# A change to a kernel

A Trainium2 kernel in Tile for eight cores. Each change is traced through the code before it is run; then its result is given, and at the end why.

## The inputs

From the reference program:

~~~python
kernel_name = 'mk_recurrent_d1_jaxref_r4_0cc78c'
_drawn_inputs = setup_float32
def setup_float32(seed: int=0):
    np.random.seed(seed)
    _w = jnp.asarray
    def _L0_attn_setup():
        import jax, jax.numpy as jnp
        import numpy as np
        B, S, D = (2, 512, 1024)
        NH, NKV = (32, 8)
        HD = D // NH
        NREP = NH // NKV
        SCALE = HD ** (-0.5)
        key = jax.random.key(0)
        kx, kq, kk, kv, ko = jax.random.split(key, 5)
        s = 0.02
        return {'x': jax.random.normal(kx, (B, S, D), dtype=jnp.float32), 'wq': jax.random.normal(kq, (D, NH * HD), dtype=jnp.float32) * s, 'wk': jax.random.normal(kk, (D, NKV * HD), dtype=jnp.float32) * s, 'wv': jax.random.normal(kv, (D, NKV * HD), dtype=jnp.float32) * s, 'wo': jax.random.normal(ko, (NH * HD, D), dtype=jnp.float32) * s}
    _L0_attn_in = _L0_attn_setup()
    def _L0_ffn_setup():
        import jax, jax.numpy as jnp
        import numpy as np
        B, S, D, O, E, R = (2, 1024, 1024, 1024, 8, 16)
        TOP_K = 2
        SCALING = 32.0 / 16.0
        key = jax.random.key(0)
        k = jax.random.split(key, 6)
        x = jax.random.normal(k[0], (B, S, D), dtype=jnp.float32)
        W_base = jax.random.normal(k[1], (O, D), dtype=jnp.float32) * 0.02
        b_base = jax.random.normal(k[2], (O,), dtype=jnp.float32) * 0.02
        W_router = jax.random.normal(k[3], (E, D), dtype=jnp.float32) * 0.01
        lora_A = jax.random.normal(k[4], (E, R, D), dtype=jnp.float32) * (1.0 / np.sqrt(D))
        lora_B = jax.random.normal(k[5], (E, O, R), dtype=jnp.float32) * 0.02
        return {'x': x, 'W_base': W_base, 'b_base': b_base, 'W_router': W_router, 'lora_A': lora_A, 'lora_B': lora_B}
    _L0_ffn_in = _L0_ffn_setup()
    _d = {'L0_attn_x': _L0_attn_in['x'], 'L0_attn_wq': _L0_attn_in['wq'], 'L0_attn_wk': _L0_attn_in['wk'], 'L0_attn_wv': _L0_attn_in['wv'], 'L0_attn_wo': _L0_attn_in['wo'], 'L0_ffn_W_base': _L0_ffn_in['W_base'], 'L0_ffn_b_base': _L0_ffn_in['b_base'], 'L0_ffn_W_router': _L0_ffn_in['W_router'], 'L0_ffn_lora_A': _L0_ffn_in['lora_A'], 'L0_ffn_lora_B': _L0_ffn_in['lora_B']}
    _x0 = _d['L0_attn_x']
    _d['L0_attn_x'] = jax.random.normal(jax.random.fold_in(jax.random.key(0), 1), (2, 2048, 1024), dtype=_x0.dtype)
    del _x0
    return _d
def setup_float32(seed=0):
    import zlib
    import numpy as np
    out = dict(_drawn_inputs(seed))
    spreads = {}
    factors = {'L0_attn_wq': 8.0,
     'L0_attn_wk': 8.0,
     'L0_attn_wv': 3.862,
     'L0_attn_wo': 3.914,
     'L0_ffn_W_base': 4.694,
     'L0_ffn_b_base': 25.433,
     'L0_ffn_W_router': 8.0,
     'L0_ffn_lora_A': 8.0,
     'L0_ffn_lora_B': 8.0}
    for name, (base, spread) in spreads.items():
        noise = np.random.default_rng([zlib.crc32(name.encode()), seed]).standard_normal(out[name].shape)
        drawn = base * np.exp(spread * noise) if base else spread * noise
        out[name] = jnp.asarray(drawn.astype(out[name].dtype))
    for name, factor in factors.items():
        out[name] = (out[name] * factor).astype(out[name].dtype)
    return out
def setup_inputs():
    return {k: jnp.asarray(v).astype(jnp.bfloat16) for k, v in setup_float32(0).items()}
~~~

## The kernel

This version passes the check below.

~~~python
import concourse.bass as bass
import concourse.tile as tile
from concourse import mybir
BF = mybir.dt.bfloat16
F32 = mybir.dt.float32
U32 = mybir.dt.uint32
AF = mybir.ActivationFunctionType
ALU = mybir.AluOpType
AX = mybir.AxisListType
ALL = ("core_a", "core_b", "hbm")
GROUP = [list(range(8))]
SCALE = 32.0 ** -0.5
SHIFT = 70.0 / SCALE
NEG = -1.0e30
def input_shard_spec():
    return {
        "L0_attn_wq": (None, ALL),
        "L0_attn_wk": (None, ALL),
        "L0_attn_wv": (None, ALL),
        "L0_ffn_W_base": (ALL, None),
        "L0_ffn_b_base": (ALL,),
        "L0_ffn_lora_B": (None, ALL, None),
    }
def kernel(tc, ins, outs):
    nc = tc.nc
    x = ins["L0_attn_x"].flatten_outer_dims() if hasattr(ins["L0_attn_x"], "flatten_outer_dims") else ins["L0_attn_x"][:, :, :].flatten_outer_dims()
    out = outs[0]
    pid = nc.sync.partition_id()
    row0 = pid * 128 + (pid // 4) * 1536
    from contextlib import ExitStack
    with ExitStack() as es:
        pool = lambda name, bufs: es.enter_context(tc.sbuf_pool(name=name, bufs=bufs))
        cst = pool("cst", 1)
        big = pool("big", 3)
        wk2 = pool("wk2", 2)
        ft = pool("ft", 5)
        sm = pool("sm", 2)
        ptp = pool("ptp", 6)
        ps_s = es.enter_context(tc.psum_pool(name="ps_s", bufs=2))
        ps_o = es.enter_context(tc.psum_pool(name="ps_o", bufs=1))
        ps_m = es.enter_context(tc.psum_pool(name="ps_m", bufs=2))
        def T(p, shape, dt, name, tag=None):
            return p.tile(shape, dt, name=name, tag=tag or name)
        E = mybir.EngineType
        prologue = ExitStack()
        prologue.enter_context(tc.manual_schedule(engines={E.PE, E.Activation, E.DVE, E.Pool, E.SP}))
        xo = [T(cst, [128, 1024], BF, f"xo{p}") for p in range(4)]
        for p in range(4):
            nc.sync.dma_start(out=xo[p][:], in_=x[bass.ds(row0 + p * 512, 128), :])
        wkv = T(cst, [128, 8, 64], BF, "wkv")
        nc.sync.dma_start(out=wkv[:, :, 0:32], in_=ins["L0_attn_wk"][:, :].rearrange("(k p) c -> p k c", p=128))
        nc.sync.dma_start(out=wkv[:, :, 32:64], in_=ins["L0_attn_wv"][:, :].rearrange("(k p) c -> p k c", p=128))
        wq = T(cst, [128, 8, 128], BF, "wq")
        nc.sync.dma_start(out=wq[:], in_=ins["L0_attn_wq"][:, :].rearrange("(k p) c -> p k c", p=128))
        wb_in = T(wk2, [128, 1024], BF, "wb_in", tag="yo")
        nc.sync.dma_start(out=wb_in[:], in_=ins["L0_ffn_W_base"][:, :])
        lb_in = T(cst, [128, 8, 16], BF, "lb_in")
        nc.sync.dma_start(out=lb_in[:], in_=ins["L0_ffn_lora_B"][:, :, :].rearrange("e o r -> o e r"))
        bcol = T(cst, [128, 1], BF, "bcol")
        nc.sync.dma_start(out=bcol[:], in_=ins["L0_ffn_b_base"][:].rearrange("(o a) -> o a", a=1))
        la_in = T(wk2, [128, 1024], BF, "la_in", tag="yo")
        nc.sync.dma_start(out=la_in[:], in_=ins["L0_ffn_lora_A"][:, :, :].flatten_outer_dims())
        wr_in = T(ft, [8, 1024], BF, "wr_in", tag="f")
        nc.sync.dma_start(out=wr_in[:], in_=ins["L0_ffn_W_router"][:, :])
        wo = T(cst, [128, 8, 1024], BF, "wo")
        def const(shape, dt, name, fill, *sels, eng=None):
            t = T(cst, shape, dt, name)
            (eng or nc.gpsimd).memset(t[:], fill)
            for pattern, cmp, v, base, cm, rows in sels:
                nc.gpsimd.affine_select(out=t[rows, :], in_=t[rows, :], pattern=pattern, compare_op=cmp, fill=v, base=base, channel_multiplier=cm)
            return t
        def zeros(shape, name, eng):
            t = T(cst, shape, BF, name)
            fl = t[:]
            if len(shape) == 3:
                fl = fl.rearrange("p a b -> p (a b)")
            eng.memset(fl.bitcast(U32), 0)
            return t
        full = slice(0, 128)
        ident = const([128, 128], BF, "ident", 0.0, ([[-1, 128]], ALU.not_equal, 1.0, 0, 1, full))
        S9 = [zeros([128, 128], f"S9{p}", nc.vector) for p in range(4)]
        mhalf = const([128, 1], F32, "mhalf", -0.5, eng=nc.vector)
        onesq = const([128, 128], BF, "onesq", 1.0, eng=nc.vector)
        KT = [zeros([128, 4, 128], f"KT{b}", nc.vector) for b in range(2)]
        mbt = [zeros([128, 4, 128], f"mbt{b}", nc.vector) for b in range(2)]
        KA = [T(cst, [128, 2048], BF, f"KA{b}") for b in range(2)]
        for b in range(2):
            nc.gpsimd.memset(KA[b][:].bitcast(U32), 0x3F803F80)
        QA = [[None, None], [None, None]]
        QA[0][0] = zeros([128, 2048], "QA00", nc.gpsimd)
        V = [T(cst, [128, 16, 34], BF, f"V{b}") for b in range(2)]
        xT = [T(cst, [128, 9, 128], BF, f"xT{p}") for p in range(4)]
        RS = [T(cst, [128, 2], F32, f"RS{p}") for p in range(4)]
        def own(p):
            pt = T(ps_m, [128, 8, 128], BF, "ptr", tag="m")
            for k in range(8):
                nc.tensor.transpose(pt[:, k, :], xo[p][:, 128 * k:128 * k + 128], ident[:])
            nc.scalar.copy(xT[p][:, 0:8, :], pt[:])
            st = T(sm, [128, 2, 6], F32, "st")
            for h in range(2):
                nc.vector.bn_stats(st[:, h, :], xo[p][:, 512 * h:512 * h + 512])
            mv = T(sm, [128, 2], F32, "mv")
            nc.vector.bn_aggr(mv[:], st[:])
            vals = T(sm, [128, 3], F32, "vals")
            ve = T(sm, [128, 1], F32, "ve")
            nc.vector.tensor_scalar(ve[:], mv[:, 1:2], 1e-5, None, op0=ALU.add)
            nc.gpsimd.tensor_tensor(vals[:, 1:2], ve[:], mhalf[:], op=ALU.pow)
            nc.vector.tensor_copy(vals[:, 0:1], mv[:, 0:1])
            s9 = S9[p]
            nc.vector.tensor_copy(s9[:, 6:7], vals[:, 0:1])
            nc.vector.tensor_tensor(vals[:, 2:3], ve[:], vals[:, 1:2], op=ALU.mult)
            nc.vector.tensor_copy(s9[:, 0:3], vals[:])
            nc.vector.tensor_tensor(s9[:, 3:6], vals[:], s9[:, 0:3], op=ALU.subtract)
            pt = T(ps_m, [128, 128], BF, "ptr1", tag="m")
            nc.tensor.transpose(pt[:], s9[:], ident[:])
            nc.vector.tensor_copy(xT[p][:, 8, :], pt[:])
            nc.vector.tensor_copy(RS[p][:, 0:1], vals[:, 1:2])
            nc.vector.tensor_scalar(RS[p][:, 1:2], vals[:, 1:2], 0.5, None, op0=ALU.mult)
        def gather(dst, src, between=None):
            with tc.collective(replica_groups=GROUP, shared_outs=[dst[:]], sems=1) as cc:
                (s,) = cc.sems
                inc = cc.remote_dma_broadcast_einops(dst[:].rearrange("p r k t -> p r (k t)"), src[:].rearrange("p k t -> p (k t)"), remote_sem=s, repeat="R p f -> S p R f")
                if between is not None:
                    between()
                cc.wait_inc(s, inc, acquire=[dst[:]])
        xall = [T(big, [128, 8, 9, 128], BF, f"xa{p}", tag="big") for p in range(3)]
        C = {}
        w9 = T(cst, [128, 192], BF, "w9")
        wbT = T(cst, [128, 10, 128], BF, "wbT")
        def sum_columns(src, n, name):
            o9 = T(cst, [n, 128], BF, name)
            nc.vector.memset(o9[:].bitcast(U32), 0)
            cs = T(sm, [n, 1], F32, name + "s")
            junk = T(ft, [128, 1024], BF, "junk", tag="f")
            nc.scalar.activation(junk[0:n, :], src, AF.Copy, scale=-1.0, accum_out=cs[:])
            nc.vector.tensor_copy(o9[:, 0:1], cs[:])
            nc.vector.tensor_copy(o9[:, 3:4], cs[:])
            nc.vector.tensor_tensor(o9[:, 6:7], cs[:], o9[:, 0:1], op=ALU.subtract)
            return o9
        def weight_sums():
            pc = T(ps_m, [128, 192], F32, "pc", tag="m")
            for k in range(8):
                nc.tensor.matmul(pc[:, 128:192], onesq[:], wkv[:, k, :], start=(k == 0), stop=(k == 7))
            for k in range(8):
                nc.tensor.matmul(pc[:, 0:128], onesq[:], wq[:, k, :], start=(k == 0), stop=(k == 7))
            chi = T(cst, [128, 192], BF, "chi")
            nc.vector.tensor_copy(chi[:], pc[:])
            clo = T(cst, [128, 192], F32, "clo")
            nc.vector.tensor_tensor(clo[:], pc[:], chi[:], op=ALU.subtract)
            nc.vector.tensor_scalar(clo[:], clo[:], C["cB"][:], None, op0=ALU.mult)
            nc.vector.scalar_tensor_tensor(w9[:], chi[:], C["cA"][:], clo[:], op0=ALU.mult, op1=ALU.add)
        def base_weights():
            pt = T(ps_m, [128, 8, 128], BF, "ptr", tag="m")
            for k in range(8):
                nc.tensor.transpose(pt[:, k, :], wb_in[:, 128 * k:128 * k + 128], ident[:])
            nc.scalar.copy(wbT[:, 0:8, :], pt[:])
            o9 = sum_columns(wb_in[:], 128, "wb9")
            nc.vector.tensor_copy(o9[:, 2:3], bcol[:])
            nc.vector.tensor_copy(o9[:, 5:6], bcol[:])
            pt = T(ps_m, [128, 2, 128], BF, "ptr2", tag="m")
            nc.tensor.transpose(pt[:, 0, :], lb_in[:].rearrange("o e r -> o (e r)"), ident[:])
            nc.tensor.transpose(pt[:, 1, :], o9[:], ident[:])
            nc.vector.tensor_copy(wbT[:, 8:10, :], pt[:])
        def between():
            C["cA"] = const([128, 1], F32, "cA", 0.0, ([[0, 1]], ALU.not_equal, -1.0, 0, 1, full), ([[0, 1]], ALU.not_equal, -1.0, -3, 1, full))
            C["cB"] = const([128, 1], F32, "cB", 0.0, ([[0, 1]], ALU.not_equal, -1.0, -6, 1, full))
            C["sel"] = const([128, 128], BF, "sel", 0.0, ([[0, 128]], ALU.not_equal, 1.0, -1, 1, full), ([[0, 128]], ALU.not_equal, 1.0, -4, 1, full))
            own(1)
            QA[0][1] = zeros([128, 2048], "QA01", nc.gpsimd)
            weight_sums()
            own(2)
            g0, g1 = slice(0, 64), slice(64, 128)
            C["cmask"] = const([128, 128], F32, "cmask", 0.0, ([[-1, 128]], ALU.is_ge, NEG, 0, 1, full))
            C["MA"] = const([128, 128], BF, "MA", 1.0, *[([[1, 128]], ALU.is_ge, 0.0, -1, -2, g) for g in (g0, g1)])
            C["MB"] = const([128, 128], BF, "MB", -30000.0, *[([[-1, 128]], ALU.is_ge, 0.0, 0, 2, g) for g in (g0, g1)])
            base_weights()
            own(3)
            C["dmask"] = const([128, 128], BF, "dmask", 3.0e38, ([[1, 128]], ALU.is_ge, 0.0, 0, -1, full))
            C["zero"] = const([128, 128], BF, "zero", 0.0)
            for b in range(2):
                nc.gpsimd.memset(V[b][:, :, 32:34], 2.0)
            for pr in range(2):
                QA[1][pr] = zeros([128, 2048], f"QA1{pr}", nc.gpsimd)
            C["flag"] = const([128, 16], F32, "flag", 1.0)
            iota8 = T(cst, [128, 8], F32, "iota8")
            nc.gpsimd.iota(iota8[:], pattern=[[1, 8]], base=0, channel_multiplier=0, allow_small_or_imprecise_dtypes=True)
            C["iota8"] = iota8
        own(0)
        gather(xall[0], xT[0], between)
        sel, cA, cB, cmask, MA, MB, dmask, zero, flag, iota8 = (C[n] for n in ("sel", "cA", "cB", "cmask", "MA", "MB", "dmask", "zero", "flag", "iota8"))
        wball = T(cst, [128, 8, 10, 128], BF, "wball")
        laT = T(cst, [128, 9, 136], BF, "laT")
        def lora_weights():
            pt = T(ps_m, [128, 8, 128], BF, "ptr", tag="m")
            for k in range(8):
                nc.tensor.transpose(pt[:, k, :], la_in[:, 128 * k:128 * k + 128], ident[:])
            nc.vector.tensor_copy(laT[:, 0:8, 0:128], pt[:])
            la9 = sum_columns(la_in[:], 128, "la9")
            wr9 = sum_columns(wr_in[:], 8, "wr9")
            yield 2
            pt = T(ps_m, [128, 8, 8], BF, "ptr8", tag="m")
            for k in range(8):
                nc.tensor.transpose(pt[:, k, :], wr_in[:, 128 * k:128 * k + 128], ident[0:8, 0:8])
            nc.vector.tensor_copy(laT[:, 0:8, 128:136], pt[:])
            yield 1
            pt = T(ps_m, [128, 136], BF, "ptr3", tag="m")
            nc.tensor.transpose(pt[:, 0:128], la9[:], ident[:])
            nc.tensor.transpose(pt[:, 128:136], wr9[:], ident[0:8, 0:8])
            nc.vector.tensor_copy(laT[:, 8, :], pt[:])
            yield 1
        QS = {}
        RB = {}
        KVS = {}
        def project_kv(p):
            xa = xall[p]
            c = slice(512 * p, 512 * p + 512)
            cp = nc.scalar.copy if p == 0 else nc.vector.tensor_copy
            rb = [None, None]
            for b in range(2):
                prs = T(ps_m, [128, 512], F32, "prs", tag="m")
                nc.tensor.matmul(prs[:], sel[:], xa[:, 4 * b:4 * b + 4, 8, :], start=True, stop=True)
                rb[b] = T(ft, [128, 512], F32, f"rb{b}", tag="f")
                cp(rb[b][:], prs[:])
                RB[b, p] = rb[b]
            yield 2
            pkv = T(ps_m, [128, 512], F32, "pkv", tag="m")
            for k in range(9):
                for b in range(2):
                    nc.tensor.matmul(pkv[64 * b:64 * b + 64, :], wkv[:, k, :] if k < 8 else w9[:, 128:192], xa[:, 4 * b:4 * b + 4, k, :], start=(k == 0), stop=(k == 8))
                if k % 3 == 2:
                    yield 3
            kvs = T(wk2, [128, 512], BF, "kvs")
            for b in range(2):
                r = slice(64 * b, 64 * b + 64)
                nc.vector.tensor_tensor(kvs[r, :], pkv[r, :], rb[b][r, :], op=ALU.mult)
            for b in range(2):
                kr = slice(64 * b, 64 * b + 32)
                if p == 0:
                    for g in range(4):
                        nc.vector.tensor_copy(KT[b][32 * g:32 * g + 32, g, :], kvs[kr, 0:128])
                nc.vector.tensor_copy(KA[b][0:32, c], kvs[kr, :])
                nc.vector.tensor_copy(KA[b][64:96, c], kvs[kr, :])
            KVS[p] = kvs
        def project_v(p):
            kvs = KVS[p]
            pv = T(ps_m, [128, 4, 4, 32], BF, "pvt", tag="m")
            for j in range(4):
                nc.tensor.transpose(pv[:, j, :, :].rearrange("t a d -> t (a d)"), kvs[:, 128 * j:128 * j + 128], ident[:])
            for bb in range(2):
                nc.vector.tensor_copy(V[bb][:, 4 * p:4 * p + 4, 0:32], pv[:, :, 2 * bb + 1, :])
            yield 1
        def project_q(p, b):
            xa = xall[p]
            c = slice(512 * p, 512 * p + 512)
            cp = nc.scalar.copy if p == 0 else nc.vector.tensor_copy
            pq = T(ps_m, [128, 512], F32, "pq", tag="m")
            for k in range(9):
                nc.tensor.matmul(pq[:], wq[:, k, :] if k < 8 else w9[:, 0:128], xa[:, 4 * b:4 * b + 4, k, :], start=(k == 0), stop=(k == 8))
                if k % 3 == 2 and k < 8:
                    yield 3
            qs = T(wk2, [128, 512], BF, f"qs{b}")
            nc.vector.tensor_tensor(qs[:], pq[:], RB[b, p][:], op=ALU.mult)
            QS[b, p] = qs
            for h in range(4):
                cp(QA[b][h // 2][64 * (h % 2):64 * (h % 2) + 32, c], qs[32 * h:32 * h + 32, :])
            yield 3
        def standin(p, b):
            qs = QS[b, p]
            c = slice(512 * p, 512 * p + 512)
            mx = T(sm, [128, 4, 4], F32, "mx")
            for i in range(4):
                ps = T(ps_m, [128, 4, 128], F32, "psx", tag="m")
                nc.tensor.matmul(ps[:], qs[:, 128 * i:128 * i + 128], KT[b][:], start=True, stop=True)
                if p == 0 and i == 0:
                    tmp = T(ft, [128, 4, 128], F32, "tmpm", tag="f")
                    nc.vector.tensor_tensor(tmp[:], ps[:], cmask[:].rearrange("p (o q) -> p o q", o=1).to_broadcast([128, 4, 128]), op=ALU.add)
                    nc.vector.tensor_reduce(mx[:, i, :], tmp[:], axis=AX.X, op=ALU.max)
                else:
                    nc.vector.tensor_reduce(mx[:, i, :], ps[:], axis=AX.X, op=ALU.max)
                yield 1
            mb = mbt[b]
            nc.vector.tensor_scalar(mb[:].rearrange("p i (h z) -> p i h z", h=4)[:, :, :, 0], mx[:], SHIFT, -1.0, op0=ALU.add, op1=ALU.mult)
            pm = T(ps_m, [128, 512], BF, "pm", tag="m")
            for i in range(4):
                nc.tensor.transpose(pm[:, 128 * i:128 * i + 128], mb[:, i, :], ident[:])
            for h in range(4):
                r = 64 * (h % 2) + 32
                cp = nc.scalar.copy if p == 0 and h % 2 else nc.vector.tensor_copy
                cp(QA[b][h // 2][r:r + 1, c], pm[32 * h:32 * h + 1, :])
            yield 1
        attT = {}
        acc = {}
        PT = {}
        def units_of(p, b):
            us = []
            for kb in range(4 * p):
                for pr in range(2):
                    us.append([(kb, pr, 0, 0)])
            d = 4 * p
            us += [[(d, pr, 0, 0)] for pr in range(2)]
            us += [[(d + 3, pr, 384, 0), (d + 1, pr, 128, 128)] for pr in range(2)]
            us += [[(d + 2, 0, 256, 0), (d + 2, 1, 256, 256)]]
            return us
        def scores(p, b, unit):
            pS = T(ps_s, [128, 2, 512], F32, "pS")
            P = T(ptp, [128, 2, 512], BF, "P")
            diag = []
            for kb, pr, off, at in unit:
                n = 512 - off
                mask = p == 0 and kb == 0
                for g in range(2):
                    r = slice(64 * g, 64 * g + 64)
                    nc.tensor.matmul(pS[:, g, at:at + n], KA[b][r, 128 * kb:128 * kb + 128], QA[b][pr][r, 512 * p + off:512 * p + 512], start=True, stop=not mask, tile_position=(64 * g, 0))
                if mask:
                    for g in range(2):
                        r = slice(64 * g, 64 * g + 64)
                        nc.tensor.matmul(pS[:, g, 0:128], MA[r, :], MB[r, :], start=False, stop=True, tile_position=(64 * g, 0))
                if kb >= 4 * p:
                    diag.append(at)
                for g in range(2):
                    PT[p, b, kb, 2 * pr + g] = (P, g, at - off)
            nc.scalar.activation(P[:], pS[:], AF.Exp, scale=SCALE)
            if diag:
                n = len(diag)
                st = diag[1] - diag[0] if n == 2 else 128
                v = P[:].rearrange("p g (c q) -> p g c q", q=st)[:, :, 0:n, 0:128]
                nc.vector.tensor_tensor(v, v, dmask[:].rearrange("p (a c q) -> p a c q", a=1, c=1).to_broadcast([128, 2, n, 128]), op=ALU.min)
        def values(p, b, unit):
            if unit[0][0] == 0 and unit[0][1] == 0:
                if b == 0:
                    attT[p] = T(wk2, [128, 2, 512], BF, "attT")
                acc[0] = T(ps_o, [128, 2, 4, 33], F32, "po")
                acc[1] = T(ps_o, [128, 2, 4, 33], F32, "pl")
                for t in range(2):
                    nc.tensor.matmul(acc[t][:].rearrange("p i h d -> p (i h d)"), zero[:], wq[:].rearrange("p k c -> p (k c)")[:, 0:264], start=True, stop=False)
            d = 4 * p
            for kb, pr, off, at in unit:
                for i in range(off // 128, 4):
                    for h in (2 * pr, 2 * pr + 1):
                        P, g, sh = PT[p, b, kb, h]
                        c = sh + 128 * i
                        nc.tensor.matmul(acc[i // 2][:, i % 2, h, :], P[:, g, c:c + 128], V[b][:, kb, 0:33], start=False, stop=(h == 3 and ((kb == d + 1 and i == 1) or (kb == d + 2 and i == 3))))
            if unit[0][0] == d + 2:
                normalise(p, b)
        def normalise(p, b):
            rl = T(sm, [128, 4, 4, 1], F32, "rl")
            at = T(wk2, [128, 4, 4, 32], BF, "at")
            for i in range(2):
                sl = slice(2 * i, 2 * i + 2)
                nc.vector.reciprocal(rl[:, sl], acc[i][:, :, :, 32:33])
                nc.vector.tensor_tensor(at[:, sl], acc[i][:, :, :, 0:32], rl[:, sl].to_broadcast([128, 2, 4, 32]), op=ALU.mult)
            nc.vector.tensor_tensor(flag[:], flag[:], rl[:].rearrange("p a b c -> p (a b c)"), op=ALU.min)
            pa = T(ps_m, [128, 512], BF, "pa", tag="m")
            for i in range(4):
                nc.tensor.transpose(pa[:, 128 * i:128 * i + 128], at[:, i, :, :].rearrange("p h d -> p (h d)"), ident[:])
            nc.vector.tensor_copy(attT[p][:, b, :], pa[:])
        G = [T(cst, [128, 1024], BF, f"G{p}") for p in range(4)]
        def gate(p):
            pr_ = T(ps_m, [128, 136], F32, "prt", tag="m")
            for k in range(9):
                nc.tensor.matmul(pr_[:], xT[p][:, k, :], laT[:, k, :], start=(k == 0), stop=(k == 8))
            yield 3
            lg = T(sm, [128, 8], F32, "lg")
            nc.vector.tensor_scalar(lg[:], pr_[:, 128:136], RS[p][:, 0:1], None, op0=ALU.mult)
            m8 = T(sm, [128, 8], F32, "m8")
            i8 = T(sm, [128, 8], U32, "i8")
            nc.vector.max_with_indices(m8[:], i8[:], lg[:])
            fi = T(sm, [128, 2], F32, "fi")
            nc.vector.tensor_copy(fi[:], i8[:, 0:2])
            e1 = T(sm, [128, 8], F32, "e1")
            nc.vector.tensor_scalar(e1[:], iota8[:], fi[:, 0:1], None, op0=ALU.is_equal)
            e2 = T(sm, [128, 8], F32, "e2")
            nc.vector.tensor_scalar(e2[:], iota8[:], fi[:, 1:2], None, op0=ALU.is_equal)
            d = T(sm, [128, 1], F32, "d")
            nc.vector.tensor_tensor(d[:], m8[:, 0:1], m8[:, 1:2], op=ALU.subtract)
            th = T(sm, [128, 1], F32, "th")
            nc.scalar.activation(th[:], d[:], AF.Tanh, scale=0.5)
            w1 = T(sm, [128, 2], F32, "w1")
            nc.vector.tensor_scalar(w1[:, 0:1], th[:], 1.0, None, op0=ALU.add)
            nc.vector.tensor_scalar(w1[:, 1:2], th[:], -1.0, 1.0, op0=ALU.mult, op1=ALU.add)
            nc.vector.tensor_scalar(e1[:], e1[:], w1[:, 0:1], None, op0=ALU.mult)
            wt = T(sm, [128, 8], F32, "wt")
            nc.vector.scalar_tensor_tensor(wt[:], e2[:], w1[:, 1:2], e1[:], op0=ALU.mult, op1=ALU.add)
            hw = T(sm, [128, 8, 16], BF, "hw")
            nc.vector.tensor_tensor(hw[:], pr_[:, 0:128].rearrange("p (e r) -> p e r", e=8), wt[:].rearrange("p (e o) -> p e o", o=1).to_broadcast([128, 8, 16]), op=ALU.mult)
            pfs = []
            hT = T(sm, [128, 128], BF, "hT")
            for n in range(2):
                pf = T(ps_m, [128, 512], F32, "pf", tag="m")
                for k in range(8):
                    nc.tensor.matmul(pf[:], xT[p][:, k, :], wball[:, 4 * n:4 * n + 4, k, :], start=(k == 0), stop=False)
                    if k % 3 == 2:
                        yield 3
                if n == 0:
                    pth = T(ps_m, [128, 128], BF, "pth", tag="m")
                    nc.tensor.transpose(pth[:], hw[:].rearrange("p e r -> p (e r)"), ident[:])
                    nc.vector.tensor_copy(hT[:], pth[:])
                nc.tensor.matmul(pf[:], xT[p][:, 8, :], wball[:, 4 * n:4 * n + 4, 9, :], start=False, stop=False)
                nc.tensor.matmul(pf[:], hT[:], wball[:, 4 * n:4 * n + 4, 8, :], start=False, stop=True)
                tt = T(ft, [128, 512], F32, "tt", tag="f")
                nc.scalar.activation(tt[:], pf[:], AF.Tanh, scale=RS[p][:, 1:2])
                nc.vector.scalar_tensor_tensor(G[p][:, 512 * n:512 * n + 512], tt[:], 1.0, pf[:], op0=ALU.add, op1=ALU.mult)
                yield 4
        AR = {}
        def exchange(p):
            ar = T(wk2, [128, 8, 128], BF, "ar")
            AR[p] = ar
            with tc.collective(replica_groups=GROUP, shared_outs=[ar[:]], sems=1) as cc:
                (s,) = cc.sems
                inc = cc.remote_dma_broadcast_einops(ar[:], attT[p][:].rearrange("p b (j t) -> p (b j) t", t=128), remote_sem=s, rearrange="R p S f -> S p R f")
                cc.wait_inc(s, inc, acquire=[ar[:]])
        def finish(p):
            ar = AR[p]
            yo = T(wk2, [128, 1024], BF, "yo")
            for n in range(2):
                sl = slice(512 * n, 512 * n + 512)
                pp = T(ps_m, [128, 512], F32, "pp", tag="m")
                for k in range(8):
                    nc.tensor.matmul(pp[:], ar[:, k, :], wo[:, k, sl], start=(k == 0), stop=(k == 7))
                    if k % 3 == 2:
                        yield 3
                y = T(ft, [128, 512], F32, "y", tag="f")
                nc.vector.scalar_tensor_tensor(y[:], pp[:], RS[p][:, 0:1], G[p][:, sl], op0=ALU.mult, op1=ALU.mult)
                nc.vector.tensor_tensor(yo[:, sl], y[:], xo[p][:, sl], op=ALU.add)
                yield 2
            oa = T(big, [128, 8, 1024], BF, f"oa{p}", tag="big")
            with tc.collective(replica_groups=GROUP, shared_outs=[oa[:]], sems=1) as cc:
                (s,) = cc.sems
                inc = cc.remote_dma_broadcast_einops(oa[:], yo[:], remote_sem=s, repeat="R p f -> S p R f")
                cc.wait_inc(s, inc, acquire=[oa[:]])
            for b in range(2):
                nc.sync.dma_start(out=out[b, 512 * p:512 * p + 512, :].rearrange("(j t) o -> t j o", t=128), in_=oa[:, 4 * b:4 * b + 4, :])
        def load_wo():
            nc.vector.tensor_copy(wo[:, 0, 0:1], QS[1, 1][:, 0:1])
            nc.scalar.dma_start(out=wo[:], in_=ins["L0_attn_wo"][:, :].rearrange("(k p) c -> p k c", p=128))
            yield 0
        def run(*gens):
            for g in gens:
                for _ in g:
                    pass
        def piece(p):
            return [project_kv(p), project_v(p), project_q(p, 0), standin(p, 0)], [project_q(p, 1), standin(p, 1)]
        run(project_kv(0), project_q(0, 0), standin(0, 0), project_v(0))
        prologue.close()
        es.enter_context(tc.manual_schedule(engines={E.PE, E.Activation}))
        gather(xall[1], xT[1])
        gather(xall[2], xT[2])
        gather(wball, wbT)
        queue = []
        def add(deadline, *gens):
            for g in gens:
                queue.append((deadline, g))
        def step(budget):
            while queue and budget > 0:
                c = next(queue[0][1], None)
                if c is None:
                    queue.pop(0)
                else:
                    budget -= c
            return budget
        units = [(p, b, u) for p in range(4) for b in range(2) for u in units_of(p, b)]
        LAG = 4
        def pv(i):
            p, b, u = units[i]
            values(p, b, u)
            if b == 1 and u[0][0] == 4 * p + 2:
                exchange(p)
                if p == 0:
                    xall.append(T(big, [128, 8, 9, 128], BF, "xa3", tag="big"))
                    gather(xall[3], xT[3])
        add((0, 1), project_q(0, 1), standin(0, 1))
        a, b_ = piece(1)
        add((1, 0), *a)
        add((1, 1), *b_)
        a, b_ = piece(2)
        plan = {1: [((2, 0), a), ((2, 1), b_), ((2, 1), [lora_weights(), load_wo(), gate(0), gate(1)])]}
        a, b_ = piece(3)
        plan[2] = [((3, 0), a), ((3, 1), b_), ((3, 1), [gate(2), finish(0), gate(3)])]
        plan[3] = [((9, 9), [finish(1), finish(2)])]
        rate = {0: 3.0, 1: 3.0, 2: 2.4, 3: 1.0}
        carry = 0.0
        N = len(units)
        for i in range(0, N, 2):
            for j in (i, i + 1):
                p, b, u = units[j]
                if j == 0 or (p, b) != units[j - 1][:2]:
                    while queue and queue[0][0] <= (p, b):
                        run(queue.pop(0)[1])
                    if b == 0:
                        for dl, gens in plan.get(p, []):
                            add(dl, *gens)
                scores(p, b, u)
            for j in (i - LAG, i + 1 - LAG):
                if j >= 0:
                    pv(j)
            carry = min(step(carry + 2 * rate[p]), 4.0)
        for i in range(N - LAG, N):
            pv(i)
        while queue:
            run(queue.pop(0)[1])
        run(finish(3))
~~~

## The check

Each version is built for the chip and then run in the instruction-level simulator with its race detector on. The run must end, and the outputs must be finite and agree with the reference within bounds. A version can fail by a data race, a semaphore race, a deadlock, NaN or inf, wrong values, a read of memory that it has not written, or a refusal by the build. The simulator fills memory that was never written with NaN and refuses most reads of bytes that still belong to an earlier tile. Tile gives a tile its slot at its first write; tiles of one tag take their slots in the order in which the code first writes them, while other ready work may be reordered; a deadlock over slots is found when the kernel is built.

## Change 1, to the kernel above

~~~diff
--- before.py
+++ after.py
@@ -12,6 +12,7 @@
 SCALE = 32.0 ** -0.5
 SHIFT = 70.0 / SCALE
 NEG = -1.0e30
+WARM = 8
 def input_shard_spec():
     return {
         "L0_attn_wq": (None, ALL),
@@ -91,34 +92,42 @@
         V = [T(cst, [128, 16, 34], BF, f"V{b}") for b in range(2)]
         xT = [T(cst, [128, 9, 128], BF, f"xT{p}") for p in range(4)]
         RS = [T(cst, [128, 2], F32, f"RS{p}") for p in range(4)]
-        def own(p):
+        VAL, VE, STT = {}, {}, {}
+        def own_t(p):
             pt = T(ps_m, [128, 8, 128], BF, "ptr", tag="m")
             for k in range(8):
                 nc.tensor.transpose(pt[:, k, :], xo[p][:, 128 * k:128 * k + 128], ident[:])
             nc.scalar.copy(xT[p][:, 0:8, :], pt[:])
-            st = T(sm, [128, 2, 6], F32, "st")
-            for h in range(2):
-                nc.vector.bn_stats(st[:, h, :], xo[p][:, 512 * h:512 * h + 512])
+        def stat_half(p, h):
+            if h == 0:
+                STT[p] = T(sm, [128, 2, 6], F32, "st")
+            nc.vector.bn_stats(STT[p][:, h, :], xo[p][:, 512 * h:512 * h + 512])
+        def stat_pow(p):
             mv = T(sm, [128, 2], F32, "mv")
-            nc.vector.bn_aggr(mv[:], st[:])
-            vals = T(sm, [128, 3], F32, "vals")
-            ve = T(sm, [128, 1], F32, "ve")
+            nc.vector.bn_aggr(mv[:], STT[p][:])
+            vals = T(cst, [128, 3], F32, f"vals{p}")
+            ve = T(cst, [128, 1], F32, f"ve{p}")
             nc.vector.tensor_scalar(ve[:], mv[:, 1:2], 1e-5, None, op0=ALU.add)
             nc.gpsimd.tensor_tensor(vals[:, 1:2], ve[:], mhalf[:], op=ALU.pow)
             nc.vector.tensor_copy(vals[:, 0:1], mv[:, 0:1])
-            s9 = S9[p]
-            nc.vector.tensor_copy(s9[:, 6:7], vals[:, 0:1])
-            nc.vector.tensor_tensor(vals[:, 2:3], ve[:], vals[:, 1:2], op=ALU.mult)
+            nc.vector.tensor_copy(S9[p][:, 6:7], vals[:, 0:1])
+            VAL[p], VE[p] = vals, ve
+        def stat_rows(p):
+            vals, s9 = VAL[p], S9[p]
+            nc.vector.tensor_tensor(vals[:, 2:3], VE[p][:], vals[:, 1:2], op=ALU.mult)
             nc.vector.tensor_copy(s9[:, 0:3], vals[:])
             nc.vector.tensor_tensor(s9[:, 3:6], vals[:], s9[:, 0:3], op=ALU.subtract)
             pt = T(ps_m, [128, 128], BF, "ptr1", tag="m")
             nc.tensor.transpose(pt[:], s9[:], ident[:])
             nc.vector.tensor_copy(xT[p][:, 8, :], pt[:])
-            nc.vector.tensor_copy(RS[p][:, 0:1], vals[:, 1:2])
-            nc.vector.tensor_scalar(RS[p][:, 1:2], vals[:, 1:2], 0.5, None, op0=ALU.mult)
-        def gather(dst, src, between=None):
+        def stat_rs(p):
+            nc.vector.tensor_copy(RS[p][:, 0:1], VAL[p][:, 1:2])
+            nc.vector.tensor_scalar(RS[p][:, 1:2], VAL[p][:, 1:2], 0.5, None, op0=ALU.mult)
+        def gather(dst, src, before=None, between=None):
             with tc.collective(replica_groups=GROUP, shared_outs=[dst[:]], sems=1) as cc:
                 (s,) = cc.sems
+                if before is not None:
+                    before()
                 inc = cc.remote_dma_broadcast_einops(dst[:].rearrange("p r k t -> p r (k t)"), src[:].rearrange("p k t -> p (k t)"), remote_sem=s, repeat="R p f -> S p R f")
                 if between is not None:
                     between()
@@ -161,20 +170,40 @@
             nc.tensor.transpose(pt[:, 0, :], lb_in[:].rearrange("o e r -> o (e r)"), ident[:])
             nc.tensor.transpose(pt[:, 1, :], o9[:], ident[:])
             nc.vector.tensor_copy(wbT[:, 8:10, :], pt[:])
+        def before():
+            own_t(0)
+            stat_half(0, 0)
+            stat_half(0, 1)
+            stat_pow(0)
+            stat_half(1, 0)
+            stat_rows(0)
         def between():
+            own_t(1)
+            stat_half(1, 1)
+            stat_pow(1)
+            stat_half(2, 0)
+            stat_half(2, 1)
+            stat_pow(2)
+            stat_rows(1)
             C["cA"] = const([128, 1], F32, "cA", 0.0, ([[0, 1]], ALU.not_equal, -1.0, 0, 1, full), ([[0, 1]], ALU.not_equal, -1.0, -3, 1, full))
             C["cB"] = const([128, 1], F32, "cB", 0.0, ([[0, 1]], ALU.not_equal, -1.0, -6, 1, full))
             C["sel"] = const([128, 128], BF, "sel", 0.0, ([[0, 128]], ALU.not_equal, 1.0, -1, 1, full), ([[0, 128]], ALU.not_equal, 1.0, -4, 1, full))
-            own(1)
+            stat_half(3, 0)
+            stat_half(3, 1)
+            stat_pow(3)
+            own_t(2)
+            weight_sums()
+            stat_rows(2)
             QA[0][1] = zeros([128, 2048], "QA01", nc.gpsimd)
-            weight_sums()
-            own(2)
+            own_t(3)
+            stat_rows(3)
+            C["cmask"] = const([128, 128], F32, "cmask", 0.0, ([[-1, 128]], ALU.is_ge, NEG, 0, 1, full))
+            base_weights()
+            for p in range(4):
+                stat_rs(p)
             g0, g1 = slice(0, 64), slice(64, 128)
-            C["cmask"] = const([128, 128], F32, "cmask", 0.0, ([[-1, 128]], ALU.is_ge, NEG, 0, 1, full))
             C["MA"] = const([128, 128], BF, "MA", 1.0, *[([[1, 128]], ALU.is_ge, 0.0, -1, -2, g) for g in (g0, g1)])
             C["MB"] = const([128, 128], BF, "MB", -30000.0, *[([[-1, 128]], ALU.is_ge, 0.0, 0, 2, g) for g in (g0, g1)])
-            base_weights()
-            own(3)
             C["dmask"] = const([128, 128], BF, "dmask", 3.0e38, ([[1, 128]], ALU.is_ge, 0.0, 0, -1, full))
             C["zero"] = const([128, 128], BF, "zero", 0.0)
             for b in range(2):
@@ -185,8 +214,10 @@
             iota8 = T(cst, [128, 8], F32, "iota8")
             nc.gpsimd.iota(iota8[:], pattern=[[1, 8]], base=0, channel_multiplier=0, allow_small_or_imprecise_dtypes=True)
             C["iota8"] = iota8
-        own(0)
-        gather(xall[0], xT[0], between)
+            warm = T(ps_m, [128, 512], F32, "warm", tag="m")
+            for _ in range(WARM):
+                nc.tensor.matmul(warm[:], ident[:], KA[0][:, 0:512], start=True, stop=True)
+        gather(xall[0], xT[0], before, between)
         sel, cA, cB, cmask, MA, MB, dmask, zero, flag, iota8 = (C[n] for n in ("sel", "cA", "cB", "cmask", "MA", "MB", "dmask", "zero", "flag", "iota8"))
         wball = T(cst, [128, 8, 10, 128], BF, "wball")
         laT = T(cst, [128, 9, 136], BF, "laT")
@@ -222,13 +253,13 @@
                 rb[b] = T(ft, [128, 512], F32, f"rb{b}", tag="f")
                 cp(rb[b][:], prs[:])
                 RB[b, p] = rb[b]
-            yield 2
+            yield 2, False, False
             pkv = T(ps_m, [128, 512], F32, "pkv", tag="m")
             for k in range(9):
                 for b in range(2):
                     nc.tensor.matmul(pkv[64 * b:64 * b + 64, :], wkv[:, k, :] if k < 8 else w9[:, 128:192], xa[:, 4 * b:4 * b + 4, k, :], start=(k == 0), stop=(k == 8))
                 if k % 3 == 2:
-                    yield 3
+                    yield 3, False, k < 8
             kvs = T(wk2, [128, 512], BF, "kvs")
             for b in range(2):
                 r = slice(64 * b, 64 * b + 64)
@@ -241,6 +272,7 @@
                 nc.vector.tensor_copy(KA[b][0:32, c], kvs[kr, :])
                 nc.vector.tensor_copy(KA[b][64:96, c], kvs[kr, :])
             KVS[p] = kvs
+            yield 0, True, False
         def project_v(p):
             kvs = KVS[p]
             pv = T(ps_m, [128, 4, 4, 32], BF, "pvt", tag="m")
@@ -248,7 +280,7 @@
                 nc.tensor.transpose(pv[:, j, :, :].rearrange("t a d -> t (a d)"), kvs[:, 128 * j:128 * j + 128], ident[:])
             for bb in range(2):
                 nc.vector.tensor_copy(V[bb][:, 4 * p:4 * p + 4, 0:32], pv[:, :, 2 * bb + 1, :])
-            yield 1
+            yield 1, False
         def project_q(p, b):
             xa = xall[p]
             c = slice(512 * p, 512 * p + 512)
@@ -257,13 +289,13 @@
             for k in range(9):
                 nc.tensor.matmul(pq[:], wq[:, k, :] if k < 8 else w9[:, 0:128], xa[:, 4 * b:4 * b + 4, k, :], start=(k == 0), stop=(k == 8))
                 if k % 3 == 2 and k < 8:
-                    yield 3
+                    yield 3, False, True
             qs = T(wk2, [128, 512], BF, f"qs{b}")
             nc.vector.tensor_tensor(qs[:], pq[:], RB[b, p][:], op=ALU.mult)
             QS[b, p] = qs
             for h in range(4):
                 cp(QA[b][h // 2][64 * (h % 2):64 * (h % 2) + 32, c], qs[32 * h:32 * h + 32, :])
-            yield 3
+            yield 3, True
         def standin(p, b):
             qs = QS[b, p]
             c = slice(512 * p, 512 * p + 512)
@@ -277,7 +309,8 @@
                     nc.vector.tensor_reduce(mx[:, i, :], tmp[:], axis=AX.X, op=ALU.max)
                 else:
                     nc.vector.tensor_reduce(mx[:, i, :], ps[:], axis=AX.X, op=ALU.max)
-                yield 1
+                if i % 2:
+                    yield 2, True
             mb = mbt[b]
             nc.vector.tensor_scalar(mb[:].rearrange("p i (h z) -> p i h z", h=4)[:, :, :, 0], mx[:], SHIFT, -1.0, op0=ALU.add, op1=ALU.mult)
             pm = T(ps_m, [128, 512], BF, "pm", tag="m")
@@ -287,7 +320,7 @@
                 r = 64 * (h % 2) + 32
                 cp = nc.scalar.copy if p == 0 and h % 2 else nc.vector.tensor_copy
                 cp(QA[b][h // 2][r:r + 1, c], pm[32 * h:32 * h + 1, :])
-            yield 1
+            yield 1, True
         attT = {}
         acc = {}
         PT = {}
@@ -340,8 +373,7 @@
                         P, g, sh = PT[p, b, kb, h]
                         c = sh + 128 * i
                         nc.tensor.matmul(acc[i // 2][:, i % 2, h, :], P[:, g, c:c + 128], V[b][:, kb, 0:33], start=False, stop=(h == 3 and ((kb == d + 1 and i == 1) or (kb == d + 2 and i == 3))))
-            if unit[0][0] == d + 2:
-                normalise(p, b)
+        AT = {}
         def normalise(p, b):
             rl = T(sm, [128, 4, 4, 1], F32, "rl")
             at = T(wk2, [128, 4, 4, 32], BF, "at")
@@ -350,6 +382,9 @@
                 nc.vector.reciprocal(rl[:, sl], acc[i][:, :, :, 32:33])
                 nc.vector.tensor_tensor(at[:, sl], acc[i][:, :, :, 0:32], rl[:, sl].to_broadcast([128, 2, 4, 32]), op=ALU.mult)
             nc.vector.tensor_tensor(flag[:], flag[:], rl[:].rearrange("p a b c -> p (a b c)"), op=ALU.min)
+            AT[p, b] = at
+        def to_features(p, b):
+            at = AT[p, b]
             pa = T(ps_m, [128, 512], BF, "pa", tag="m")
             for i in range(4):
                 nc.tensor.transpose(pa[:, 128 * i:128 * i + 128], at[:, i, :, :].rearrange("p h d -> p (h d)"), ident[:])
@@ -359,7 +394,7 @@
             pr_ = T(ps_m, [128, 136], F32, "prt", tag="m")
             for k in range(9):
                 nc.tensor.matmul(pr_[:], xT[p][:, k, :], laT[:, k, :], start=(k == 0), stop=(k == 8))
-            yield 3
+            yield 3, False
             lg = T(sm, [128, 8], F32, "lg")
             nc.vector.tensor_scalar(lg[:], pr_[:, 128:136], RS[p][:, 0:1], None, op0=ALU.mult)
             m8 = T(sm, [128, 8], F32, "m8")
@@ -383,24 +418,24 @@
             nc.vector.scalar_tensor_tensor(wt[:], e2[:], w1[:, 1:2], e1[:], op0=ALU.mult, op1=ALU.add)
             hw = T(sm, [128, 8, 16], BF, "hw")
             nc.vector.tensor_tensor(hw[:], pr_[:, 0:128].rearrange("p (e r) -> p e r", e=8), wt[:].rearrange("p (e o) -> p e o", o=1).to_broadcast([128, 8, 16]), op=ALU.mult)
-            pfs = []
+            yield 0, True, False
             hT = T(sm, [128, 128], BF, "hT")
+            pth = T(ps_m, [128, 128], BF, "pth", tag="m")
+            nc.tensor.transpose(pth[:], hw[:].rearrange("p e r -> p (e r)"), ident[:])
+            nc.vector.tensor_copy(hT[:], pth[:])
             for n in range(2):
                 pf = T(ps_m, [128, 512], F32, "pf", tag="m")
+                ws = wball[:, 4 * n:4 * n + 4]
                 for k in range(8):
-                    nc.tensor.matmul(pf[:], xT[p][:, k, :], wball[:, 4 * n:4 * n + 4, k, :], start=(k == 0), stop=False)
+                    nc.tensor.matmul(pf[:], xT[p][:, k, :], ws[:, :, k, :], start=(k == 0), stop=False)
                     if k % 3 == 2:
-                        yield 3
-                if n == 0:
-                    pth = T(ps_m, [128, 128], BF, "pth", tag="m")
-                    nc.tensor.transpose(pth[:], hw[:].rearrange("p e r -> p (e r)"), ident[:])
-                    nc.vector.tensor_copy(hT[:], pth[:])
-                nc.tensor.matmul(pf[:], xT[p][:, 8, :], wball[:, 4 * n:4 * n + 4, 9, :], start=False, stop=False)
-                nc.tensor.matmul(pf[:], hT[:], wball[:, 4 * n:4 * n + 4, 8, :], start=False, stop=True)
+                        yield 3, False, True
+                nc.tensor.matmul(pf[:], xT[p][:, 8, :], ws[:, :, 9, :], start=False, stop=False)
+                nc.tensor.matmul(pf[:], hT[:], ws[:, :, 8, :], start=False, stop=True)
                 tt = T(ft, [128, 512], F32, "tt", tag="f")
                 nc.scalar.activation(tt[:], pf[:], AF.Tanh, scale=RS[p][:, 1:2])
                 nc.vector.scalar_tensor_tensor(G[p][:, 512 * n:512 * n + 512], tt[:], 1.0, pf[:], op0=ALU.add, op1=ALU.mult)
-                yield 4
+                yield 4, False
         AR = {}
         def exchange(p):
             ar = T(wk2, [128, 8, 128], BF, "ar")
@@ -418,11 +453,11 @@
                 for k in range(8):
                     nc.tensor.matmul(pp[:], ar[:, k, :], wo[:, k, sl], start=(k == 0), stop=(k == 7))
                     if k % 3 == 2:
-                        yield 3
+                        yield 3, False, True
                 y = T(ft, [128, 512], F32, "y", tag="f")
                 nc.vector.scalar_tensor_tensor(y[:], pp[:], RS[p][:, 0:1], G[p][:, sl], op0=ALU.mult, op1=ALU.mult)
                 nc.vector.tensor_tensor(yo[:, sl], y[:], xo[p][:, sl], op=ALU.add)
-                yield 2
+                yield 2, False
             oa = T(big, [128, 8, 1024], BF, f"oa{p}", tag="big")
             with tc.collective(replica_groups=GROUP, shared_outs=[oa[:]], sems=1) as cc:
                 (s,) = cc.sems
@@ -431,9 +466,9 @@
             for b in range(2):
                 nc.sync.dma_start(out=out[b, 512 * p:512 * p + 512, :].rearrange("(j t) o -> t j o", t=128), in_=oa[:, 4 * b:4 * b + 4, :])
         def load_wo():
-            nc.vector.tensor_copy(wo[:, 0, 0:1], QS[1, 1][:, 0:1])
+            nc.vector.tensor_copy(wo[:, 0, 0:1], QS[0, 1][:, 0:1])
             nc.scalar.dma_start(out=wo[:], in_=ins["L0_attn_wo"][:, :].rearrange("(k p) c -> p k c", p=128))
-            yield 0
+            yield 0, False
         def run(*gens):
             for g in gens:
                 for _ in g:
@@ -446,56 +481,98 @@
         gather(xall[1], xT[1])
         gather(xall[2], xT[2])
         gather(wball, wbT)
-        queue = []
-        def add(deadline, *gens):
+        queues = {0: [], 1: []}
+        resume = {0: 0, 1: 0}
+        spent = {0: 0.0, 1: 0.0}
+        state = {"open": None, "carry": 0.0}
+        def add(q, when, *gens):
             for g in gens:
-                queue.append((deadline, g))
-        def step(budget):
-            while queue and budget > 0:
-                c = next(queue[0][1], None)
-                if c is None:
-                    queue.pop(0)
-                else:
-                    budget -= c
-            return budget
+                queues[q].append((when, g))
+        def advance(q, now):
+            while queues[q]:
+                r = next(queues[q][0][1], None)
+                if r is not None:
+                    r = tuple(r) + (False,) * (3 - len(r)) if isinstance(r, tuple) else (r, False, False)
+                    state["open"] = q if r[2] else None
+                    if r[1]:
+                        resume[q] = now + 1
+                    spent[q] += r[0]
+                    return r[0]
+                queues[q].pop(0)
+            return None
+        def ready(q, now):
+            return bool(queues[q]) and resume[q] <= now and (q == 0 or queues[q][0][0] <= now)
+        def close(now):
+            while state["open"] is not None:
+                advance(state["open"], now)
+        def fill(now, budget, share):
+            want = budget + state["carry"]
+            while want > 0:
+                q = state["open"]
+                if q is None:
+                    can = [c for c in (0, 1) if ready(c, now)]
+                    if not can:
+                        break
+                    q = min(can, key=lambda c: spent[c] / max(share if c == 0 else 1 - share, 0.01))
+                r = advance(q, now)
+                if r is None:
+                    continue
+                want -= r
+            state["carry"] = min(want, 4.0)
+        def flush(now, when):
+            while queues[0] and queues[0][0][0] <= when:
+                close(now)
+                advance(0, now)
         units = [(p, b, u) for p in range(4) for b in range(2) for u in units_of(p, b)]
+        N = len(units)
+        start = {}
+        for i, (p, b, u) in enumerate(units):
+            start.setdefault((p, b), i)
         LAG = 4
+        later = []
         def pv(i):
             p, b, u = units[i]
             values(p, b, u)
-            if b == 1 and u[0][0] == 4 * p + 2:
-                exchange(p)
-                if p == 0:
-                    xall.append(T(big, [128, 8, 9, 128], BF, "xa3", tag="big"))
-                    gather(xall[3], xT[3])
-        add((0, 1), project_q(0, 1), standin(0, 1))
-        a, b_ = piece(1)
-        add((1, 0), *a)
-        add((1, 1), *b_)
-        a, b_ = piece(2)
-        plan = {1: [((2, 0), a), ((2, 1), b_), ((2, 1), [lora_weights(), load_wo(), gate(0), gate(1)])]}
-        a, b_ = piece(3)
-        plan[2] = [((3, 0), a), ((3, 1), b_), ((3, 1), [gate(2), finish(0), gate(3)])]
-        plan[3] = [((9, 9), [finish(1), finish(2)])]
-        rate = {0: 3.0, 1: 3.0, 2: 2.4, 3: 1.0}
-        carry = 0.0
-        N = len(units)
+            if u[0][0] == 4 * p + 2:
+                normalise(p, b)
+                later.append((p, b))
+        def settle():
+            while later:
+                p, b = later.pop(0)
+                to_features(p, b)
+                if b == 1:
+                    exchange(p)
+                    if p == 0:
+                        xall.append(T(big, [128, 8, 9, 128], BF, "xa3", tag="big"))
+                        gather(xall[3], xT[3])
+        add(0, start[0, 1], project_q(0, 1), standin(0, 1))
+        for p in range(1, 4):
+            a, b_ = piece(p)
+            add(0, start[p, 0], *a)
+            add(0, start[p, 1], *b_)
+        add(1, start[1, 0], lora_weights())
+        add(1, start[1, 0] + 6, load_wo(), gate(0), gate(1))
+        add(1, start[2, 0] + 10, finish(0), gate(2), gate(3))
+        add(1, start[3, 0] + 10, finish(1))
+        add(1, start[3, 0] + 16, finish(2))
+        rate = {0: (12.0, 1.0), 1: (6.5, 0.6), 2: (5.4, 0.45), 3: (3.0, 0.0)}
         for i in range(0, N, 2):
             for j in (i, i + 1):
                 p, b, u = units[j]
-                if j == 0 or (p, b) != units[j - 1][:2]:
-                    while queue and queue[0][0] <= (p, b):
-                        run(queue.pop(0)[1])
-                    if b == 0:
-                        for dl, gens in plan.get(p, []):
-                            add(dl, *gens)
+                if start[p, b] == j:
+                    flush(i, j)
                 scores(p, b, u)
-            for j in (i - LAG, i + 1 - LAG):
-                if j >= 0:
-                    pv(j)
-            carry = min(step(carry + 2 * rate[p]), 4.0)
+            settle()
+            if i >= LAG:
+                pv(i - LAG)
+            fill(i, *rate[p])
+            if i >= LAG:
+                pv(i + 1 - LAG)
         for i in range(N - LAG, N):
             pv(i)
-        while queue:
-            run(queue.pop(0)[1])
+            if i % 2 and state["open"] is None:
+                settle()
+        while queues[1]:
+            advance(1, N)
+        settle()
         run(finish(3))
~~~

### Trace

1. Hunks in order.
 - `WARM = 8` is new.
 - `own` becomes `own_t`, `stat_half`, `stat_pow`, `stat_rows`, `stat_rs`. `vals`/`ve` move from `sm` to `cst`, one per p.
 - `gather` gains `before`, called inside the collective.
 - `between` is reordered, and eight `warm` matmuls (tag "m") are added.
 - Generators yield (cost, pause, open). `gate` moves `pth` ahead of `pf`.
 - `normalise` is split from `to_features`, which writes `pa` (tag "m").
 - `load_wo` reads `QS[0, 1]`.
 - Two queues with `open`, `resume`, `carry` replace one. `settle` holds the transposes and the exchanges.

2. Statistics: who writes before the first read? `stat_pow(p)` writes `vals[:, 1:2]` on Pool and `vals[:, 0:1]` on DVE. `stat_rows` writes `vals[:, 2:3]` before `s9[:, 0:3]` reads all three. S9 column 6 is written in `stat_pow`, columns 0:6 in `stat_rows`, and the rest are zeroed. Tag "st" has 2 slots: `STT[2]` comes after `stat_pow(1)` and `STT[3]` after `stat_pow(2)`, so readers of the older tile already stand earlier. Each `VAL[p]` has its own tile, which closes overwriting.

3. Prologue order, with all engines in code order. `before` gives xT[0][0:8] by `own_t(0)` and xT[0][8] by `stat_rows(0)`, ahead of the broadcast that reads xT[0]. In `between`, `cA` and `cB` precede `weight_sums`; pow(1) and pow(2) precede those selects on Pool, and their DVE inputs precede too. Every wait points backward in code order, so no cycle forms. `stat_rs` is first used in `gate`. RS is complete by then.

4. The `warm` tile: 512 fp32 is 2 KiB, one bank. `ident` and `KA[0][:, 0:512]` are both bf16, and KA was memset across all 128 partitions. Each matmul has start=True, and nobody reads the result. The tile frees after its last matmul. The later write to KA[0][0:32] is an ordinary tracked write after read. PSUM stays 4 + 2 + 2 = 8 banks. In SBUF, eight small tiles replace four `sm` slots: about 128 bytes at 32-byte padding.

5. Unit indices: (p,b) starts at 0, 5, 10, 23, 36, 57, 78, 107, and N = 136. Last units are 4, 9, 22, 35, 56, 77, 106, 135. Their `settle` falls at i = 10, 14, 28, 40, 62, 82, 112 and at the end.

6. `advance` pops a finished generator and starts the next without testing its `when`. Does something run before its data? At i=4 the flush for 5 runs on into `project_kv(1)`'s first segment; xall[1] was gathered earlier. At i=10 the flush finishes piece(1)'s first half, so `QS[0, 1]` exists; the same fill runs lora (2, 1, 1) and then `load_wo` early. Its source is there. `finish(0)` starts at i=32, after exchange(0) at 14. `finish(1)` starts at i=70, after exchange(1) at 40. `finish(2)` follows `finish(1)`, whose second half waits for 88, after exchange(2) at 82. No name is missing.

7. Tag "m" has two slots. Can two held tiles block a third? At most one accumulation is `open`, but two tiles stay live across a non-open yield: `pkv` after k=8 (readers on DVE) and `pr_` after `yield 3, False` (released through `th` on the ordered Activation queue). `settle` adds `pa` without testing `open`. A cycle would need `pr_` held, an accumulation open in queue 0, and `pa`, with `th` placed after later exps.

8. By hand around the settles:
 - i=10: the flush opened `project_q(1,1)`, one slot; `pa` takes the other.
 - i=16: gate(0) spends 3, then its pause segment with `th` in the same fill.
 - i=22: gate(1) likewise, then `pkv` opens for p=2.
 - i=24: `pkv` completes and stays held.
 - i=26: gate(1) does `pth`, then `pf` 3, 3 and stays open.
 - i=28: `pa` of (1,0) meets `pkv` held and `pf` open.
 
 Does that lock? `pkv`'s readers are the two `kvs` multiplies. They stand later in code (emitted at i=32), but they need only the finished `pkv`, `rb`, and a `kvs` slot whose old tile was read by `project_v`. The main phase orders only `E.PE, E.Activation`; DVE work that is ready may go first. So `pkv` frees and `pa` proceeds.

9. Remaining settles. At 40 nothing is held. At i=48 `pkv` of p=3 and `pr_` of gate(2) are both held, yet no new "m" tile is written before the i=50 fill emits `th` and the `kvs` multiplies. At 58 gate(3) emits `th` in its own fill. At 62 and 82 nothing is held. At 112 at most a `pp` is open. The `pr_`-plus-open-plus-`pa` pattern of step 7 does not arise.

10. Other slots. `ptp`, 6 slots: scores(i), (i+1) with pv back to i-4 is exactly six, and pv(i-4), (i-3) precede scores(i+2). `acc`: `normalise` is emitted in `pv` of the last unit, before the next group's zero matmul. `at` and `attT` have two slots with readers one settle later. `big`: `oa0` follows the last reads of xa1 (i=10); `oa1` those of xa2 (i=36). `ar` of p=2 replaces ar0, whose `finish(0)` reads end by i=48.

11. Values. `flush` completes piece(p) halves before `scores` of that (p,b), V included. `gate` keeps the same three groups of matmuls into `pf`, with `hT` written earlier. On the TensorE queue, the Trainium skill states that matmuls complete in program order, so splitting accumulation across yields adds nothing out of order. `wball` and `laT` are written before gate(0). At the end, `settle` runs exchange(3), then `finish(3)`.

12. Forecast: no certain fault was found. The riskiest access is `pa` at i=28 with both "m" slots taken. It is closed by the main schedule ordering only PE and Activation, which lets the `kvs` multiplies on DVE go ahead. The residual risk is a slot deadlock if the hand count is off. A pass is expected.

Verdict before the run: it passes the check (chance of passing: 77 in 100).

### Result

The version passed the check.

## Why change 1 passed

A near version deadlocked:

~~~text
concourse.bass_interp.DeadlockException: Deadlock detected!
Tile pth_2074 (needed by I-2075, InstMatmult from kernel.py::429) is waiting for a slot of tag 'm' of pool 'ps_m' (bufs=2); all of that tag's slots are held by pf_2031, pq_2002.
If the tiles on a line above must be live at the same time, raise bufs= for their tag or give some of them another tag.
Core 0, ins I-2076, InstTensorCopy from kernel.py::430 deadlocked waiting for instruction I-2075, InstMatmult from kernel.py::429 to complete in instruction I-2076
Core 0, ins I-2079, InstMatmult from kernel.py::368 deadlocked waiting for instruction I-2075, InstMatmult from kernel.py::429 to start in instruction I-2079
[cut]
~~~

From that version to this one (the hunks that bear on the fault; 2 others are left out):

~~~diff
--- before.py
+++ after.py
@@ -260,5 +260,5 @@
                     nc.tensor.matmul(pkv[64 * b:64 * b + 64, :], wkv[:, k, :] if k < 8 else w9[:, 128:192], xa[:, 4 * b:4 * b + 4, k, :], start=(k == 0), stop=(k == 8))
                 if k % 3 == 2:
-                    yield 3, False
+                    yield 3, False, k < 8
             kvs = T(wk2, [128, 512], BF, "kvs")
             for b in range(2):
@@ -290,5 +290,5 @@
                 nc.tensor.matmul(pq[:], wq[:, k, :] if k < 8 else w9[:, 0:128], xa[:, 4 * b:4 * b + 4, k, :], start=(k == 0), stop=(k == 8))
                 if k % 3 == 2 and k < 8:
-                    yield 3, False
+                    yield 3, False, True
             qs = T(wk2, [128, 512], BF, f"qs{b}")
             nc.vector.tensor_tensor(qs[:], pq[:], RB[b, p][:], op=ALU.mult)
@@ -419,5 +419,9 @@
             hw = T(sm, [128, 8, 16], BF, "hw")
             nc.vector.tensor_tensor(hw[:], pr_[:, 0:128].rearrange("p (e r) -> p e r", e=8), wt[:].rearrange("p (e o) -> p e o", o=1).to_broadcast([128, 8, 16]), op=ALU.mult)
+            yield 0, True, False
             hT = T(sm, [128, 128], BF, "hT")
+            pth = T(ps_m, [128, 128], BF, "pth", tag="m")
+            nc.tensor.transpose(pth[:], hw[:].rearrange("p e r -> p (e r)"), ident[:])
+            nc.vector.tensor_copy(hT[:], pth[:])
             for n in range(2):
                 pf = T(ps_m, [128, 512], F32, "pf", tag="m")
@@ -425,10 +429,6 @@
                 for k in range(8):
                     nc.tensor.matmul(pf[:], xT[p][:, k, :], ws[:, :, k, :], start=(k == 0), stop=False)
-                    if k == 5 and n == 0:
-                        pth = T(ps_m, [128, 128], BF, "pth", tag="m")
-                        nc.tensor.transpose(pth[:], hw[:].rearrange("p e r -> p (e r)"), ident[:])
-                        nc.vector.tensor_copy(hT[:], pth[:])
                     if k % 3 == 2:
-                        yield 3, k == 5 and n == 0
+                        yield 3, False, True
                 nc.tensor.matmul(pf[:], xT[p][:, 8, :], ws[:, :, 9, :], start=False, stop=False)
                 nc.tensor.matmul(pf[:], hT[:], ws[:, :, 8, :], start=False, stop=True)
@@ -454,5 +454,5 @@
                     nc.tensor.matmul(pp[:], ar[:, k, :], wo[:, k, sl], start=(k == 0), stop=(k == 7))
                     if k % 3 == 2:
-                        yield 3, False
+                        yield 3, False, True
                 y = T(ft, [128, 512], F32, "y", tag="f")
                 nc.vector.scalar_tensor_tensor(y[:], pp[:], RS[p][:, 0:1], G[p][:, sl], op0=ALU.mult, op1=ALU.mult)
@@ -484,32 +484,44 @@
         queues = {0: [], 1: []}
         resume = {0: 0, 1: 0}
+        spent = {0: 0.0, 1: 0.0}
+        state = {"open": None, "carry": 0.0}
         def add(q, when, *gens):
             for g in gens:
                 queues[q].append((when, g))
-        def advance(q):
+        def advance(q, now):
             while queues[q]:
                 r = next(queues[q][0][1], None)
                 if r is not None:
-                    return r
+                    r = tuple(r) + (False,) * (3 - len(r)) if isinstance(r, tuple) else (r, False, False)
+                    state["open"] = q if r[2] else None
+                    if r[1]:
+                        resume[q] = now + 1
+                    spent[q] += r[0]
+                    return r[0]
                 queues[q].pop(0)
             return None
+        def ready(q, now):
+            return bool(queues[q]) and resume[q] <= now and (q == 0 or queues[q][0][0] <= now)
+        def close(now):
+            while state["open"] is not None:
+                advance(state["open"], now)
         def fill(now, budget, share):
-            for q in (0, 1):
-                want = budget * (share if q == 0 else 1 - share) + credit[q]
-                while want > 0 and resume[q] <= now and queues[q] and (q == 0 or queues[q][0][0] <= now):
-                    r = advance(q)
-                    if r is None:
+            want = budget + state["carry"]
+            while want > 0:
+                q = state["open"]
+                if q is None:
+                    can = [c for c in (0, 1) if ready(c, now)]
+                    if not can:
                         break
-                    want -= r[0]
-                    if r[1]:
-                        resume[q] = now + 1
-                credit[q] = min(want, 6.0)
+                    q = min(can, key=lambda c: spent[c] / max(share if c == 0 else 1 - share, 0.01))
+                r = advance(q, now)
+                if r is None:
+                    continue
+                want -= r
+            state["carry"] = min(want, 4.0)
         def flush(now, when):
             while queues[0] and queues[0][0][0] <= when:
-                r = advance(0)
-                if r is not None and r[1] and queues[1] and queues[1][0][0] <= now:
-                    for _ in range(2):
-                        advance(1)
-        credit = {0: 0.0, 1: 0.0}
+                close(now)
+                advance(0, now)
         units = [(p, b, u) for p in range(4) for b in range(2) for u in units_of(p, b)]
         N = len(units)
@@ -559,8 +571,8 @@
         for i in range(N - LAG, N):
             pv(i)
-            if i % 2:
+            if i % 2 and state["open"] is None:
                 settle()
         while queues[1]:
-            advance(1)
+            advance(1, N)
         settle()
         run(finish(3))
~~~

The place most likely to break is tag "m" of `ps_m`, which has two slots shared by every projection, gate and finish tile. Two work queues now interleave, so two accumulations could be left half done, each holding a slot, while a third "m" tile is needed.

The near version did that: `pth` waited while all slots were "held by pf_2031, pq_2002". There `pq` was suspended at `yield 3, False`, and `gate` allocated `pth` at `k == 5 and n == 0`, inside its own open `pf`. The transpose stands ahead of the matmuls that would finish `pf` and `pq`, and PE keeps code order under `manual_schedule`, so neither slot could be freed.

Two edits remove this. `pth` is now written before `pf` exists. Mid-accumulation yields carry a third value, stored by `state["open"] = q if r[2] else None`; `fill` then takes `q = state["open"]`, and `flush` calls `close(now)`, so only the open generator advances until its tile is complete. At most one queue accumulation is unfinished. `pa` from `settle` therefore has the other slot, or waits for a complete tile such as `pkv` whose readers are on DVE, which the main phase does not order. The tail guards `settle` with `state["open"] is None`. The rule comes from the code and the message.

On a chip. No chip run of this version is shown, and a pass in the simulator leaves that open.

The trace in hindsight. The forecast was right. Steps 7 to 9 decided it: one open accumulation, and complete tiles released by readers that PE order does not block.

Step 10's count for `ptp` holds: the first pv in a trip comes after both scores, so units i-4 to i+1 are six live tiles. Step 5's starts recount to 0, 5, 10, 23, 36, 57, 78, 107 and N = 136.

Steps 8 and 9 rest on hand schedules of `fill` whose intermediate trips no message confirms. The run settles step 12's doubt about a slot deadlock.

To carry over. When generators sharing a two-slot PSUM tag are interleaved on an engine kept in code order, check that no third tile is requested while two unfinished accumulations hold the slots.
